# A change to a kernel

A Trainium2 kernel in raw Bass. Each change is traced through the code before it is run; then its result is given, and at the end why.

## The inputs

From the reference program:

~~~python
kernel_name = 'mk_adaln_d2_jaxref_r8_e86b7f'
~~~

The reference program's inputs, by name, type and shape:

~~~text
L0_attn_x: float32 [8, 1024, 128]
L0_attn_Wq: float32 [512, 128]
L0_attn_Wk: float32 [512, 128]
L0_attn_Wv: float32 [1024, 128]
L0_ffn_w_q: float32 [128, 2048]
L0_ffn_bn_gamma: float32 [2048]
L0_ffn_bn_beta: float32 [2048]
L0_ffn_keys: float32 [8, 32, 2, 128]
L0_ffn_down_embed: float32 [1024, 128]
L0_ffn_up_embed: float32 [1024, 128]
L0_c: float32 [8, 128]
L0_wmod: float32 [128, 768]
L1_attn_W_qkva: float32 [384, 128]
L1_attn_gamma: float32 [128]
L1_ffn_W_r: float32 [128, 128]
L1_ffn_W_k: float32 [128, 128]
L1_ffn_W_v: float32 [128, 128]
L1_ffn_mu_r: float32 [128]
L1_ffn_mu_k: float32 [128]
L1_c: float32 [8, 128]
L1_wmod: float32 [128, 768]
~~~

## The kernel

This version passes the check below. Parts that the changes do not touch are left out, as marked.

~~~python
from contextlib import ExitStack
import concourse.bass as bass
from concourse import mybir
P = 128
B, N, D = 8, 1024, 128
TB = N // P
TT = B * TB
H, R = 8, 64
G = 16
NK, TOPK = 32, 8
STEPS_LOOP = 79
LN_EPS, BN_EPS, NORM_EPS = 1e-5, 1e-5, 1e-12
# ... lines 13 to 18 left out
F16 = mybir.dt.float16
U16 = mybir.dt.uint16
U32 = mybir.dt.uint32
def spread(ap, axis, count):
    ap = ap.unsqueeze(axis)
    shape = list(ap.shape)
    shape[axis] = count
    return ap.broadcast_to(shape)
# ... lines 27 to 33 left out
def build_modulation(nc, tag, cT, wmod, small_ident, mod, last_gate, ones, banks):
    with ExitStack() as ctx:
        c_sb = ctx.enter_context(nc.sbuf_tensor(f"c_sb{tag}", [P, B], F32))
        w_sb = ctx.enter_context(nc.sbuf_tensor(f"wmod_sb{tag}", [P, 6 * D], F32))
        e_sb = ctx.enter_context(nc.sbuf_tensor(f"e_sb{tag}", [P, 3, B], F32))
        id_sb = ctx.enter_context(nc.sbuf_tensor(f"small_ident{tag}", [B, B], F32))
        pick = ctx.enter_context(nc.sbuf_tensor(f"pick{tag}", [B, B, P], F32))
        rows = ctx.enter_context(nc.sbuf_tensor(f"mod_rows{tag}", [B, 6 * D], F32))
# ... lines 42 to 50 left out
        steps = ctx.enter_context(nc.semaphore(f"mod_steps{tag}"))
        block = ctx.enter_context(nc.Block())
        def part(k):
            return slice(k * 384, (k + 1) * 384)
        @block.sync
        def _(sp):
            sp.dma_start(c_sb[:], cT).then_inc(loaded, 16)
            sp.dma_start(id_sb[:], small_ident).then_inc(loaded, 16)
            sp.dma_start(w_sb[:], wmod).then_inc(loaded, 16)
        @block.scalar
        def _(act):
            act.wait_ge(loaded, 48)
            nc.scalar.activation(e_sb[:, 0, :], c_sb[:], ACT.Exp, scale=-1.0).then_inc(exp_done, 1)
            for b in range(B):
                act.wait_ge(bank_full, 2 * b + 1)
                nc.scalar.activation(mod[:, 0:3, b, :], banks[b % 2][:, 0:384].rearrange("p (j d) -> p j d", j=3), ACT.Copy).then_inc(low_read, 1)
        @block.tensor
        def _(pe):
            pe.wait_ge(loaded, 48)
            pe.wait_ge(silu_ready, 1)
            for k in range(2):
                mm = nc.tensor.matmul(banks[0][0:B, k * 512:k * 512 + 384], e_sb[:, 1, :], w_sb[:, part(k)], start=True, stop=True)
            mm.then_inc(rows_full, 1)
            pe.wait_ge(rows_ready, 1)
            for b in range(B):
# ... lines 76 to 78 left out
                for k in range(2):
                    nc.tensor.matmul(banks[b % 2][:, k * 512:k * 512 + 384], pick[:, b, :], rows[:, part(k)], start=True, stop=True).then_inc(bank_full, 1)
        @block.vector
        def _(dve):
# ... lines 83 to 88 left out
            nc.vector.tensor_tensor(e_sb[:, 1, :], e_sb[:, 2, :], c_sb[:], ALU.mult).then_inc(silu_ready, 1)
# ... lines 90 to 109 left out
def build_attention(nc, x_dram, w_qk, wv, xt, mod, ident, ident_dram, half_neg, bank2, ring, obank, x_scratch):
    with ExitStack() as ctx:
        def sb(name, shape, dt=F32):
            return ctx.enter_context(nc.sbuf_tensor(name, shape, dt))
        def sem(name):
            return ctx.enter_context(nc.semaphore(name))
# ... lines 116 to 156 left out
        steps = sem("attn_steps")
        turns = sem("turns")
        primed = [hT_ready, lo_ready, v_ready, rows_maxed, neg_ready, *st_free, *o_read]
        def iteration_uses(b, h):
            g, last = b * H + h, b == B - 1
# ... lines 162 to 210 left out
        def _(sp):
            sp.dma_start(xt[:, 0:TB, :], x_dram[:, 0:TB, :]).then_inc(first_x_loaded, 16)
            sp.dma_start(w_qk_sb[:], w_qk).then_inc(w_loaded, 16)
            sp.dma_start(ident[:], ident_dram).then_inc(w_loaded, 16)
            sp.dma_start(wv_sb[:], wv).then_inc(w_loaded, 16)
            for b in range(1, B):
                sp.dma_start(xt[:, b * TB:(b + 1) * TB, :], x_dram[:, b * TB:(b + 1) * TB, :]).then_inc(x_loaded, 16)
            with sp.Fori(0, B) as b:
                sp.wait_ge(x_ready, b + 1)
                sp.dma_start(x_scratch[:, bass.ds(b * TB, TB), :], xt[:, bass.ds(b * TB, TB), :]).then_inc(x_stored, 16)
        @block.gpsimd
        def _(pool):
# ... lines 223 to 234 left out
            def body(b, first, last):
                for h in range(H):
                    g = b * H + h
                    for s in range(2 * TB):
# ... lines 239 to 242 left out
                        if not last and h == 4 and s == 1:
# ... lines 244 to 249 left out
        def _(act):
            def wait_full(b, at):
                act.wait_ge(ring_full[bank_of(at)], filled(b, at))
            def turned_h(b, ahead):
                for k in range(2):
                    at = located(b, "t", ahead, k)
                    wait_full(b, at)
                    nc.scalar.activation(hT[:, k * HALF:(k + 1) * HALF], ring[bank_of(at)][:], ACT.Copy).then_inc(hT_ready, 1)
            def q_and_k(b, h):
# ... lines 259 to 261 left out
                for k in range(2):
                    cols = slice(k * HALF, (k + 1) * HALF)
# ... lines 264 to 266 left out
                    nc.scalar.activation(q_hh[s][0:R, cols], bank[0:R, :], ACT.Copy).then_inc(hi_ready, 1)
                    nc.scalar.activation(k_hl[s][0:R, cols], bank[R:P, :], ACT.Copy).then_inc(hi_ready, 1)
                    nc.scalar.activation(q_hh[s][R:P, cols], bank[0:R, :], ACT.Copy).then_inc(hi_ready, 1)
            def v_out(b, h):
# ... lines 271 to 273 left out
                for k in range(2):
                    at = located(b, "v", h, k)
                    wait_full(b, at)
                    nc.scalar.activation(v_one[h % 2][:, 4 * k:4 * k + 4, 0:D], ring[bank_of(at)][:].rearrange("p (m d) -> p m d", m=4), ACT.Copy).then_inc(v_ready, 1)
            def negated_max(b, h):
                for k in range(2):
                    at = located(b, "r", h, k)
                    wait_full(b, at)
                    nc.scalar.activation(q_lm[h % 2][R:R + 1, k * HALF:(k + 1) * HALF], ring[bank_of(at)][0:1, :], ACT.Copy, scale=-1.0).then_inc(neg_ready, 1)
# ... lines 283 to 288 left out
            def body(b, first, last):
                for h in range(H):
                    more = not (last and h == H - 1)
                    for s in range(2 * TB):
# ... lines 293 to 297 left out
                        if s == 14 and h == H - 2 and not last:
                            turned_h(b, 1)
                    if not (last and h >= H - 2):
# ... lines 301 to 309 left out
        def _(dve):
# ... lines 311 to 318 left out
            def norm_step(link, n, src, dst, scale, shift, count, ready, before_dst=None):
                mean, total, var, rstd = (stats[:, j, :] for j in range(4))
                if n == 0:
                    nc.vector.sem_inc(turns, 1)
                    link(nc.vector.tensor_reduce(mean, src, AX.X, ALU.add))
                    link(nc.vector.tensor_scalar(mean, mean, 1.0 / D, None, ALU.mult))
                elif n == 1:
                    link(nc.vector.tensor_tensor(centred[:], src, spread(mean, 2, D), ALU.subtract))
                elif n == 2:
                    link(nc.vector.tensor_tensor(h_tok[:], centred[:], centred[:], ALU.mult))
                elif n == 3:
                    link(nc.vector.tensor_reduce(total, h_tok[:], AX.X, ALU.add))
                elif n == 4:
                    nc.vector.tensor_scalar(var, total, 1.0 / D, LN_EPS, ALU.mult, ALU.add).then_inc(var_ready, 1)
                elif n == 5:
                    dve.wait_ge(rstd_ready, count)
                    link(nc.vector.tensor_tensor(centred[:], centred[:], spread(rstd, 2, D), ALU.mult))
                elif n == 6:
                    link(nc.vector.tensor_tensor(centred[:], centred[:], scale, ALU.mult))
# ... lines 338 to 341 left out
            def tiles_of(b):
                return xt[:, bass.ds(b * TB, TB), :] if not isinstance(b, int) else xt[:, b * TB:(b + 1) * TB, :]
            def row(j, b):
                return spread(mod[:, j, bass.ds(b, 1), :].rearrange("p o d -> p (o d)"), 1, TB)
            def first_norm(link, n, b, count):
                norm_step(link, n, tiles_of(b), h_tok[:], row(1, b), row(0, b), count, h_ready)
            def second_norm(link, n, b, count):
                norm_step(link, n, tiles_of(b), tiles_of(b), row(4, b), row(3, b), count, h2_ready, (x_stored, 16 * b + 16))
            def q_and_k(b, h):
# ... lines 351 to 353 left out
                for k in range(2):
                    cols = slice(k * HALF, (k + 1) * HALF)
                    bank = ring[bank_of(located(b, "p", h, k))]
                    dve.wait_ge(hi_ready, 6 * g + 3 * k + 3)
                    nc.vector.tensor_tensor(q_lm[s][0:R, cols], bank[0:R, :], q_hh[s][0:R, cols].bitcast(F32), ALU.subtract).then_inc(lo_ready, 1)
                    nc.vector.tensor_tensor(k_hl[s][R:P, cols], bank[R:P, :], k_hl[s][0:R, cols].bitcast(F32), ALU.subtract).then_inc(lo_ready, 1)
# ... lines 360 to 372 left out
            def gather_output(link, g, h, half, j):
# ... lines 374 to 377 left out
                if h % H == 0:
                    out = nc.vector.tensor_scalar(acc[:, tile, :], o[:, 0:D], recip[:, tile:tile + 1], None, ALU.mult)
                else:
                    dve.wait_ge(o_read[j % 2], 2 * u + j // 2 + 1)
                    out = nc.vector.scalar_tensor_tensor(acc[:, tile, :], o[:, 0:D], recip[:, tile:tile + 1], acc[:, tile, :], ALU.mult, ALU.add)
                out.then_inc(o_read[j % 2], 1)
            def residual(link, b):
                for r in range(2):
                    dve.wait_ge(o_read[r], (b + 1) * (4 * H) + 1)
                link(nc.vector.tensor_tensor(acc[:], acc[:], row(2, b), ALU.mult))
                nc.vector.tensor_tensor(tiles_of(b), tiles_of(b), acc[:], ALU.add).then_inc(x_ready, 1)
                dve.wait_ge(x_ready, b + 1)
            def body(b, first, last, base):
                link = Chain(dve, steps, base)
                for h in range(H):
                    more = not (last and h == H - 1)
                    for s in range(2 * TB):
# ... lines 395 to 408 left out
                        if s >= 11 and h in (3, 4) and not last:
# ... lines 410 to 413 left out
                    if not (last and h >= H - 2):
                        q_and_k(b, h + 2)
                return link.n
            link = Chain(dve, steps, 0)
            dve.wait_ge(w_loaded, 48)
            link(nc.vector.tensor_copy(ident_r[:], ident[:]))
# ... lines 420 to 435 left out
            link = Chain(dve, steps, done)
# ... lines 437 to 443 left out
        def _(pe):
            pe.wait_ge(w_loaded, 48)
            pe.wait_ge(consts, 5)
            def take(b, at):
                if at >= 2:
                    sem_, count = released(b, at - 2)
                    pe.wait_ge(sem_, count + 1)
# ... lines 451 to 453 left out
            def turn_h(b, ahead):
                pe.wait_ge(h_ready, b + ahead + 1)
                for k in range(2):
                    at = located(b, "t", ahead, k)
                    bank = take(b, at)
                    for i in range(4):
                        mm = nc.tensor.transpose(bank[:, i * P:(i + 1) * P], h_tok[:, 4 * k + i, :], ident[:])
                    give(at, mm)
# ... lines 462 to 467 left out
            def v_of(b, h):
                for k in range(2):
                    at = located(b, "v", h, k)
                    bank = take(b, at)
                    for i in range(4):
                        t = 4 * k + i
                        mm = nc.tensor.matmul(bank[:, i * D:(i + 1) * D], hT[:, t * P:(t + 1) * P], wv_sb[:, h % H, :], start=True, stop=True)
                    give(at, mm)
# ... lines 476 to 483 left out
            def turn_max(b, h):
                pe.wait_ge(max_ready, b * H + h + 1)
                for k in range(2):
                    at = located(b, "r", h, k)
                    bank = take(b, at)
                    for i in range(4):
                        mm = nc.tensor.matmul(bank[0:1, i * P:(i + 1) * P], row_max[:, 4 * k + i:4 * k + i + 1], ident_r[:], start=True, stop=True)
                    give(at, mm)
            def scores(b, h, s):
# ... lines 493 to 498 left out
                keys, queries = slice(i * P, (i + 1) * P), slice(half * HALF, (half + 1) * HALF)
                nc.tensor.matmul(st[s % 4], k_hl[w][:, keys], q_hh[w][:, queries], start=True, stop=False)
                nc.tensor.matmul(st[s % 4], k_h1[w][:, keys], q_lm[w][:, queries], start=False, stop=True).then_inc(st_full[s % 4], 1)
            def products(g, h, half, i):
# ... lines 503 to 509 left out
                cols = slice(j * P, (j + 1) * P)
                for m in range(4 * (i % 2), 4 * (i % 2) + 4):
                    mm = nc.tensor.matmul(obank[j % 2][:, 0:D + 1], probs[:, half, m, cols], v_one[h % 2][:, m, :], start=(m == 0), stop=(m == TB - 1))
                if i % 2 == 1:
                    mm.then_inc(o_full[j % 2], 1)
            def body(b, first, last):
                for h in range(H):
                    more = not (last and h == H - 1)
                    for s in range(2 * TB):
# ... lines 519 to 528 left out
                        if s == 13 and h == H - 2 and not last:
                            turn_h(b, 1)
                    if not (last and h >= H - 2):
# ... lines 532 to 534 left out
            for i in range(TB):
                score_rows(0, 0, i)
            v_of(0, 0)
            turn_max(0, 0)
            q_and_k(0, 1, 0)
            batches(pe, body)
            for i in (6, 7):
                products(B * H - 1, H - 1, 0, i)
# ... lines 543 to 549 stand in the diff
            return ctx.enter_context(nc.sbuf_tensor(name, shape, dt))
        def sem(name):
            return ctx.enter_context(nc.semaphore(name))
        wq_sb = sb("pk_wq", [P, G, P])
        wqT = sb("pk_wqT", [P, G, D])
        keysT = sb("keysT", [P, G, NK])
        keys_s = sb("keys_scaled", [P, G, NK])
        gamma = sb("pk_gamma", [P, G])
# ... lines 558 to 564 left out
        experts_loaded = sem("pk_experts_loaded")
        consts_made = sem("pk_consts_made")
# ... lines 567 to 576 left out
        keys_ready = sem("pk_keys")
        bias_done = sem("pk_bias")
        tables_done = sem("pk_tables")
        steps = sem("pk_steps")
        block = ctx.enter_context(nc.Block())
        @block.sync
        def _(sp):
            for dst, src in ((wq_sb, "w_q"), (wqT, "w_qT"), (keysT, "keysT"), (gamma, "bn_gamma"), (beta, "bn_beta")):
# ... lines 585 to 598 stand in the diff
            nc.gpsimd.tensor_tensor(var[:, 2, :], var[:, 1, :], half_neg[:, 0:G], ALU.pow).then_inc(rstd_ready, 1)
        @block.vector
        def _(dve):
            link = Chain(dve, steps, 0)
            nc.vector.tensor_reduce(tile_sum[:], hc[:].rearrange("p t d -> p d t"), AX.X, ALU.add).then_inc(tile_sum_ready, 1)
            dve.wait_ge(sum_done, 1)
            nc.vector.tensor_scalar(mean_b[:], banks[0][:, 0:D], 1.0 / ntok, None, ALU.mult).then_inc(mean_ready, 1)
            dve.wait_ge(mean_ready, 1)
            for b in range(B):
                tiles = slice(b * TB, (b + 1) * TB)
                nc.vector.tensor_tensor(hc[:, tiles, :], hc[:, tiles, :], spread(mean_b[:], 1, TB), ALU.subtract).then_inc(hc_ready, 1)
            dve.wait_ge(sum_done, 2)
            link(nc.vector.tensor_scalar(mean_col[:], banks[1][:, 0:1], 1.0 / ntok, None, ALU.mult))
            dve.wait_ge(bias_done, 1)
            link(nc.vector.tensor_copy(sim_bias[:], wide[0:1, 512:1024]))
            dve.wait_ge(gram_done, 1)
            nc.vector.tensor_scalar(cov[:], banks[0][:, 0:D], 1.0 / ntok, None, ALU.mult).then_inc(cov_ready, 1)
            for k in range(4):
                groups = slice(4 * k, 4 * k + 4)
                dve.wait_ge(wc_full, k + 1)
                nc.vector.tensor_tensor(prod[:], banks[2 + k % 2][:].rearrange("p (g d) -> p g d", g=4), wqT[:, groups, :], ALU.mult).then_inc(wc_read, 1)
                dve.wait_ge(wc_read, k + 1)
                link(nc.vector.tensor_reduce(var[:, 0, groups], prod[:], AX.X, ALU.add))
            nc.vector.tensor_scalar(var[:, 1, :], var[:, 0, :], BN_EPS, None, ALU.add).then_inc(var_ready, 1)
            dve.wait_ge(rstd_ready, 1)
            link(nc.vector.tensor_tensor(var[:, 3, :], var[:, 2, :], gamma[:], ALU.mult))
# ... lines 625 to 631 stand in the diff
            nc.tensor.matmul(banks[0][:, 0:D], ones[:], tile_sum[:], start=True, stop=True).then_inc(sum_done, 1)
            nc.tensor.matmul(banks[1][:, 0:1], tile_sum[:], ones[:, 0:1], start=True, stop=True).then_inc(sum_done, 1)
            pe.wait_ge(loaded, 80)
            for g in range(G):
                mm = nc.tensor.matmul(wide[0:1, 512 + g * NK:512 + (g + 1) * NK], beta[:, g:g + 1], keysT[:, g, :], start=True, stop=True)
            mm.then_inc(bias_done, 1)
            pe.wait_ge(mean_ready, 1)
            for t in range(TT):
                if t % TB == 0:
                    pe.wait_ge(hc_ready, t // TB + 1)
                mm = nc.tensor.matmul(banks[0][:, 0:D], hc[:, t, :], hc[:, t, :], start=(t == 0), stop=(t == TT - 1))
            mm.then_inc(gram_done, 1)
            pe.wait_ge(cov_ready, 1)
            for k in range(4):
                if k >= 2:
                    pe.wait_ge(wc_read, k - 1)
                for g in range(4):
                    mm = nc.tensor.matmul(banks[2 + k % 2][:, g * D:(g + 1) * D], wq_sb[:, 4 * k + g, :], cov[:], start=True, stop=True)
                mm.then_inc(wc_full, 1)
            pe.wait_ge(keys_ready, 1)
            for g in range(G):
                mm = nc.tensor.matmul(wide[:, g * NK:(g + 1) * NK], wqT[:, g, :], keys_s[:, g, :], start=True, stop=True)
            mm.then_inc(tables_done, 1)
PAIRS = TT // 2
# ... lines 656 to 662 stand in the diff
        def sem(name):
            return ctx.enter_context(nc.semaphore(name))
        low_hot = sb("low_hot", [P, P, P], F16)
        hcT = sb("hcT", [P, 2 * P])
        hT = sb("pk_hT", [P, 2 * P])
        act_g = sb("act_g", [P, 8, 2 * P])
        z = sb("z", [P, 8, 2, P])
        sims = sb("sims", [P, 2, 2, H, NK])
        top = sb("top", [P, 2, 2 * H, TOPK])
        top_i = sb("top_i", [P, 2, 2 * H, TOPK], U16)
# ... lines 673 to 679 stand in the diff
        expd = sb("expd", [P, 2 * H, TOPK])
# ... lines 681 to 688 stand in the diff
        turns = sem("ex_turns")
        apart = sem("ex_apart")
        steps = sem("ex_steps")
        turned_h = sem("ex_turned_h")
        hT_ready = sem("ex_hT")
        sims_full = sem("ex_sims_full")
        sims_read = sem("ex_sims_read")
        less_max = sem("ex_less_max")
# ... lines 697 to 699 left out
        weights_ready = sem("ex_weights")
        turned = sem("ex_turned")
        ids_ready = sem("ex_ids")
        coarse_ready = sem("ex_coarse")
        fine_ready = sem("ex_fine")
        hots_ready = sem("ex_hots")
        g_full = sem("ex_g_full")
        g_ready = sem("ex_g_ready")
        w_full = sem("ex_w_full")
        z_ready = sem("ex_z")
        out_full = sem("ex_out_full")
        out_read = sem("ex_out_read")
        sim_bank = [banks[2], banks[3]]
        turn_bank, h_bank = banks[0], banks[1]
        block = ctx.enter_context(nc.Block())
        @block.sync
        def _(sp):
            sp.dma_start(x2[:], x_scratch).then_inc(x_back, 16)
            sp.wait_ge(x_back, 16)
        @block.scalar
        def _(act):
            def front(u):
                act.wait_ge(turned_h, u + 1)
                nc.scalar.activation(hcT[:], h_bank[:, 0:2 * P], ACT.Copy).then_inc(hT_ready, 1)
                nc.scalar.activation(hT[:], h_bank[:, 0:2 * P], ACT.Identity, bias=mean_col[:]).then_inc(hT_ready, 1)
                for q in range(2):
                    act.wait_ge(sims_full, 2 * u + q + 1)
                    nc.scalar.activation(sims[:, q].rearrange("p s h k -> p (s h k)"), sim_bank[q][:], ACT.Copy).then_inc(sims_read, 1)
            def exponentials(u):
                act.wait_ge(less_max, u + 1)
                nc.scalar.activation(expd[:], expd[:], ACT.Exp).then_inc(exp_done, 1)
                act.wait_ge(split_ready, u + 1)
                nc.scalar.activation(to_turn[:, 0:2, :], chosen_u[:, 1:3, :], ACT.Copy).then_inc(cast_done, 1)
# ... lines 733 to 740 stand in the diff
                    nc.scalar.activation(act_g[:, 4 * k:4 * k + 4, :], wide[k][:].rearrange("p (e t) -> p e t", e=4),
                                         ACT.Gelu_apprx_tanh).then_inc(g_ready, 1)
            def back(u):
                act.wait_ge(out_full, u + 1)
                nc.scalar.activation(hc[:, bass.ds(2 * u, 2), :], turn_bank[:, 0:256].rearrange("p (q d) -> p q d", q=2), ACT.Copy, scale=1.0 / W_SCALE).then_inc(out_read, 1)
            nc.scalar.sem_inc(out_read, 1)
            front(0)
            exponentials(0)
# ... lines 749 to 763 left out
        def _(dve):
            x_top, y_top = top[:, 0], top[:, 1]
            x_id, y_id = (top_i[:, s].rearrange("p g k -> p k g") for s in range(2))
            def front(u, base):
                link = Chain(dve, steps, base)
                dve.wait_ge(sims_read, 2 * u + 2)
                nc.vector.sem_inc(apart, 1)
                for q in range(2):
                    for s in range(2):
                        for h in range(H):
                            last = nc.vector.max(top[:, s, q * H + h, :], sims[:, q, s, h, :])
                link(last)
                nc.vector.sem_inc(apart, 1)
                for q in range(2):
                    for s in range(2):
                        for h in range(H):
                            nc.vector.max_index(top_i[:, s, q * H + h, :], top[:, s, q * H + h, :], sims[:, q, s, h, :])
                nc.vector.tensor_tensor(cand[:, :, 0:8], spread(x_top[:, :, 0], 2, 8), y_top, ALU.add)
                nc.vector.tensor_tensor(cand[:, :, 8:12], spread(x_top[:, :, 1], 2, 4), y_top[:, :, 0:4], ALU.add)
                nc.vector.tensor_tensor(cand[:, :, 12:16].rearrange("p g (a b) -> p g a b", a=2), spread(x_top[:, :, 2:4], 3, 2), spread(y_top[:, :, 0:2], 2, 2), ALU.add)
                link(nc.vector.tensor_tensor(cand[:, :, 16:20], x_top[:, :, 4:8], spread(y_top[:, :, 0], 2, 4), ALU.add))
                nc.vector.sem_inc(apart, 1)
                for g in range(2 * H):
                    nc.vector.max(best[:, g, :], cand[:, g, :])
                for at, a, n in ((0, 0, 8), (8, 1, 4), (12, 2, 2), (14, 3, 2)):
                    nc.vector.scalar_tensor_tensor(slot_ids[:, at:at + n, :], spread(x_id[:, a, :], 1, n), float(NK), y_id[:, 0:n, :], ALU.mult, ALU.add)
                link(nc.vector.scalar_tensor_tensor(slot_ids[:, 16:20, :], x_id[:, 4:8, :], float(NK), spread(y_id[:, 0, :], 1, 4), ALU.mult, ALU.add))
# ... lines 791 to 801 stand in the diff
                link.n += 1
                link(nc.vector.tensor_tensor(hot[:, 0:10], hot[:, 0:10], hot[:, 10:20], ALU.add))
                nc.vector.reciprocal(tot[:, 1, :], tot[:, 0, :]).then_inc(steps, 1)
                link.n += 1
                link(nc.vector.tensor_tensor(hot[:, 0:5], hot[:, 0:5], hot[:, 5:10], ALU.add))
                link(nc.vector.tensor_tensor(hot[:, 0:2], hot[:, 0:2], hot[:, 2:4], ALU.add))
                link(nc.vector.tensor_tensor(hot[:, 0], hot[:, 0], hot[:, 1], ALU.add))
                link(nc.vector.tensor_tensor(chosen_u[:, 0, :], hot[:, 0], hot[:, 4], ALU.add))
# ... lines 810 to 834 stand in the diff
                dve.wait_ge(g_ready, 2 * u + 2)
# ... lines 836 to 842 stand in the diff
            n_all = n_front + STEPS_HOTS
            with dve.Fori(0, PAIRS - 1) as u:
                base = u * n_all + n_front
                n = one_hots(u, base)
                assert n == STEPS_HOTS, n
                assert front(u + 1, base + n) == n_front
                weigh(u)
            one_hots(PAIRS - 1, (PAIRS - 1) * n_all + n_front)
            weigh(PAIRS - 1)
        @block.tensor
        def _(pe):
            def front(u):
                for q in range(2):
                    src = hc[:, 2 * u + q, :] if isinstance(u, int) else hc_stage[:, q, :]
                    mm = nc.tensor.transpose(h_bank[:, q * P:(q + 1) * P], src, ident[:])
                mm.then_inc(turned_h, 1)
# ... lines 859 to 861 left out
                for q in range(2):
                    nc.tensor.matmul(sim_bank[q][:], hcT[:, q * P:(q + 1) * P], w_eff[:], start=True, stop=False)
                    nc.tensor.matmul(sim_bank[q][:], ones[0:1, :], sim_bias[:], start=False, stop=True).then_inc(sims_full, 1)
            def activations(u):
                pe.wait_ge(hT_ready, 2 * u + 2)
                for k in range(2):
                    for e in range(4):
                        col = (4 * k + e) * P
                        mm = nc.tensor.matmul(wide[k][:, e * 2 * P:(e + 1) * 2 * P], downT[:, col:col + P], hT[:], start=True, stop=True)
                    mm.then_inc(g_full, 1)
            def turn(u):
                pe.wait_ge(weights_ready, u + 1)
                pe.wait_ge(cast_done, u + 1)
                if not (isinstance(u, int) and u == 0):
                    pe.wait_ge(out_read, u)
                for s in range(3):
                    mm = nc.tensor.transpose(turn_bank[:, s * P:(s + 1) * P], to_turn[:, s, :], ident[:])
                mm.then_inc(turned, 1)
            def expert_weights(u):
                pe.wait_ge(hots_ready, 2 * u + 2)
                pe.wait_ge(g_ready, 2 * u + 2)
# ... lines 883 to 897 stand in the diff
                    for e in range(8):
                        mm = nc.tensor.matmul(turn_bank[:, q * D:(q + 1) * D], z[:, e, q, :], up[:, e, :], start=(e == 0), stop=(e == 7))
                mm.then_inc(out_full, 1)
            front(0)
            turn(0)
            activations(0)
            front(1)
            with pe.Fori(0, PAIRS - 2) as u:
                expert_weights(u)
                turn(u + 1)
                pe.wait_ge(z_ready, 4 * u + 4)
# ... lines 909 to 919 left out
        def _(pool):
            with pool.Fori(1, PAIRS - 1) as u:
                pool.wait_ge(turned_h, u + 1)
                nc.gpsimd.sem_inc(turns, 1)
                nc.gpsimd.tensor_copy(hc_stage[:], hc[:, bass.ds(2 * u + 2, 2), :]).then_inc(stage_ready, 1)
STEPS_SECOND = 16
def build_second_layer(nc, a, xt, hc, gate0, mod, gate1, ident, half_neg, ring, obank, wide, out):
    with ExitStack() as ctx:
        def sb(name, shape, dt=F32):
            return ctx.enter_context(nc.sbuf_tensor(name, shape, dt))
        def sem(name):
            return ctx.enter_context(nc.semaphore(name))
# ... lines 932 to 956 left out
        steps = sem("l1_steps")
# ... lines 958 to 972 left out
        weights_ready = sem("l1_weights")
# ... lines 974 to 987 left out
        def half(k):
            return slice(k * HALF, (k + 1) * HALF)
        @block.sync
        def _(sp):
            sp.dma_start(w_qkva[:], a["w_qkva"]).then_inc(loaded, 16)
            sp.dma_start(w_rkv[:], a["w_rkv"]).then_inc(loaded, 16)
            sp.dma_start(cols[:, 0:3], a["cols"]).then_inc(loaded, 16)
            with sp.Fori(0, B) as b:
                sp.wait_ge(x_ready, b + 1)
                sp.dma_start(out[:, bass.ds(b * TB, TB), :], xt[:, bass.ds(b * TB, TB), :]).then_inc(stored, 16)
            sp.wait_ge(stored, 16 * B)
        @block.gpsimd
        def _(pool):
            def add_experts(b):
                tiles = bass.ds(b * TB, TB)
                gate = spread(gate0[:, bass.ds(b, 1), :].rearrange("p o d -> p (o d)"), 1, TB)
                nc.gpsimd.tensor_tensor(hc[:, tiles, :], hc[:, tiles, :], gate, ALU.mult).then_inc(experts_scaled, 1)
                pool.wait_ge(experts_scaled, b + 1)
                nc.gpsimd.tensor_tensor(xt[:, tiles, :], xt[:, tiles, :], hc[:, tiles, :], ALU.add).then_inc(experts_added, 1)
# ... lines 1007 to 1025 left out
        def _(act):
# ... lines 1027 to 1029 left out
            def shifted_h(b):
                for k in range(2):
                    act.wait_ge(mix_turned, 2 * b + k + 1)
                    nc.scalar.activation(shifted[:, 1 + k * HALF:1 + (k + 1) * HALF], mix_banks[k][:], ACT.Identity,
                                         bias=mod_col[:, 0:1], scale=mod_col[:, 1:2]).then_inc(shifted_ready, 1)
            def scan_inputs(b):
                for k in range(2):
                    act.wait_ge(scan_turned, 2 * b + k + 1)
                    nc.scalar.activation(xnT[:, half(k)], ring[0][:], ACT.Copy, scale=cols[:, 3:4]).then_inc(xnT_ready, 1)
# ... lines 1039 to 1063 left out
        def _(dve):
            def tiles_of(t, b):
                return t[:, bass.ds(b * TB, TB), :]
            def row(m, b):
                return spread(m[:, bass.ds(b, 1), :].rearrange("p o d -> p (o d)"), 1, TB)
            def centre(link, which, b):
                c, st, src = centred[which], stats[which], tiles_of(xt, b)
                nc.vector.sem_inc(apart, 1)
                link(nc.vector.tensor_reduce(st[:, 0, :], src, AX.X, ALU.add))
                link(nc.vector.tensor_scalar(st[:, 0, :], st[:, 0, :], 1.0 / D, None, ALU.mult))
                nc.vector.tensor_tensor(c[:], src, spread(st[:, 0, :], 2, D), ALU.subtract).then_inc(centred_ready[which], 1)
            def variance(link, which, b):
# ... lines 1076 to 1079 left out
                nc.vector.tensor_scalar(st[:, 2, :], st[:, 1, :], 1.0 / D, LN_EPS, ALU.mult, ALU.add).then_inc(var_ready, 1)
            def centre_mix(link, b):
                nc.vector.tensor_copy(mod_col[:], mod_cols[:, bass.ds(b, 1), :].rearrange("p o c -> p (o c)")).then_inc(steps, 1)
                link.n += 1
                centre(link, "mix", b)
            def mix_h(b):
                dve.wait_ge(rstd_ready, 3 * b + 3)
                nc.vector.tensor_tensor(h_tok["mix"][:], centred["mix"][:], spread(stats["mix"][:, 3, :], 2, D), ALU.mult).then_inc(mix_h_ready, 1)
            def scan_h(link, b):
                c, h = centred["scan"], h_tok["scan"]
                dve.wait_ge(rstd_ready, 3 * b + 1)
                link(nc.vector.tensor_tensor(c[:], c[:], spread(stats["scan"][:, 3, :], 2, D), ALU.mult))
                link(nc.vector.tensor_tensor(c[:], c[:], row(mod[:, 1], b), ALU.mult))
                link(nc.vector.tensor_tensor(h[:], c[:], row(mod[:, 0], b), ALU.add))
                link(nc.vector.tensor_tensor(c[:], h[:], h[:], ALU.mult))
                nc.vector.tensor_reduce(norms[:, 0, :], c[:], AX.X, ALU.add).then_inc(var_ready, 1)
            def unit_h(link, b):
# ... lines 1097 to 1100 left out
                nc.vector.tensor_tensor(h[:], h[:], spread(norms[:, 3, :], 2, D), ALU.mult).then_inc(scan_h_ready, 1)
            def scan(link, b):
                for k in range(2):
                    dve.wait_ge(decay_ready, 2 * b + k + 1)
                    link(nc.vector.tensor_tensor_scan(scanned[:, half(k)], decay[:, half(k)], wide[1][:, half(k)], 0.0 if k == 0 else scanned[:, HALF - 1:HALF], ALU.mult, ALU.add))
                    nc.vector.tensor_tensor(y[:, half(k)], scanned[:, half(k)], wide[0][:, half(k)], ALU.mult).then_inc(y_ready, 1)
            def add_back(b, which, full, banks, gate, read):
                for k in range(2):
                    tiles = slice(4 * k, 4 * k + 4)
                    dve.wait_ge(full, 2 * b + k + 1)
                    nc.vector.tensor_tensor(centred[which][:, tiles, :], banks[k][:].rearrange("p (t d) -> p t d", t=4), row(gate, b)[:, tiles, :], ALU.mult).then_inc(read, 1)
                dve.wait_ge(read, 2 * b + 2)
                return nc.vector.tensor_tensor(tiles_of(xt, b), tiles_of(xt, b), centred[which][:], ALU.add)
            def scan_out(link, b):
                link(add_back(b, "scan", y_back, [ring[0], ring[0]], mod[:, 2], y_read))
            def gated_v(b):
                for k in range(2):
                    dve.wait_ge(v_full, 2 * b + k + 1)
                    nc.vector.tensor_tensor(rgate[:, half(k)], rgate[:, half(k)], mix_banks[k][:], ALU.mult).then_inc(rv_ready, 1)
# ... lines 1120 to 1125 left out
            nc.vector.tensor_scalar(cols[:, 3:4], cols[:, 0:1], float(D) ** 0.5, None, ALU.mult).then_inc(consts, 1)
            for i in range(2):
                nc.vector.tensor_scalar(w_now[:, i], w_rkv[:, i], cols[:, 1 + i:2 + i], None, ALU.mult).then_inc(weights_ready, 1)
            dve.wait_ge(weights_ready, 2)
            nc.vector.tensor_tensor(w_prev[:], w_rkv[:, 0:2], w_now[:], ALU.subtract).then_inc(weights_ready, 1)
# ... lines 1131 to 1134 left out
            link = Chain(dve, steps, 0)
# ... lines 1136 to 1143 left out
            with dve.Fori(1, B) as b:
                link = Chain(dve, steps, done + (b - 1) * STEPS_SECOND)
# ... lines 1146 to 1158 left out
            link = Chain(dve, steps, done + (B - 1) * STEPS_SECOND)
# ... lines 1160 to 1165 left out
        def _(pe):
            def turn(bank, src, tiles):
                for i, t in enumerate(tiles):
                    mm = nc.tensor.transpose(bank[:, i * P:(i + 1) * P], src(t), ident[:])
                return mm
# ... lines 1171 to 1180 left out
            def scan_products(b):
                for k in range(2):
# ... lines 1183 to 1185 left out
                    for j, bank in ((1, wide[1][:, half(k)]), (0, wide[0][:, half(k)]), (2, obank[0][:])):
                        mm = nc.tensor.matmul(bank, w_qkva[:, j * D:(j + 1) * D], xnT[:, half(k)], start=True, stop=True)
                    mm.then_inc(qkva_full, 1)
# ... lines 1189 to 1213 left out
            for n, bank in enumerate([ring[0], ring[1], obank[0], obank[1]]):
                for i in range(4):
                    mm = nc.tensor.transpose(bank[:, i * P:(i + 1) * P], mod[:, 3 + i % 2, 2 * n + i // 2, :], ident[:])
                mm.then_inc(mod_turned, 1)
            pe.wait_ge(loaded, 48)
            pe.wait_ge(mod_cols_ready, 4)
            pe.wait_ge(weights_ready, 3)
# ... lines 1221 to 1235 left out
def build(nc, args, out):
    with ExitStack() as ctx:
        def sb(name, shape, dt=F32):
            return ctx.enter_context(nc.sbuf_tensor(name, shape, dt))
        bank2 = [ctx.enter_context(nc.psum_tensor(f"bank2_{i}", [P, N], F32)) for i in range(2)]
        ring = [ctx.enter_context(nc.psum_tensor(f"ring{i}", [P, 512], F32)) for i in range(2)]
        obank = [ctx.enter_context(nc.psum_tensor(f"obank{i}", [P, 512], F32)) for i in range(2)]
        xt = sb("xt", [P, TT, D])
        gate0 = sb("gate0", [P, B, D])
        ident = sb("ident_sb", [P, P])
        ones = sb("ones", [P, P])
        half_neg = sb("half_neg", [P, TT])
        w_eff = sb("w_eff", [P, G * NK])
        sim_bias = sb("sim_bias", [1, G * NK])
        mean_col = sb("mean_col", [P, 1])
        banks = ring + obank
        with nc.sbuf_tensor("mod0", [P, 5, B, D], F32) as mod:
            build_modulation(nc, 0, args["c0"], args["wmod0"], args["ident"][0:B, 0:B], mod, gate0, ones, bank2)
            build_attention(nc, args["x"], args["w_qk"], args["wv"], xt, mod, ident, args["ident"], half_neg,
                            bank2, ring, obank, out)
        x2 = ctx.enter_context(nc.sbuf_tensor("x2", [P, TT, D], F32))
# ... lines 1257 to 1272 stand in the diff
        build_second_layer(nc, args, x2, xt, gate0, mod, gate1, ident, half_neg, ring, obank, bank2, out)
def kernel(**inputs):
    import numpy as np
    import concourse.bacc as bacc
    from concourse import mybir
    from concourse.bass_utils import run_bass_kernel_spmd as run
    a = {k: np.asarray(v) for k, v in inputs.items()}
    lay = {
        "x": a["L0_attn_x"].reshape(64, 128, 128).transpose(1, 0, 2),
        "w_qk": np.concatenate([a["L0_attn_Wq"].reshape(8, 64, 128), a["L0_attn_Wk"].reshape(8, 64, 128)], axis=1).transpose(2, 0, 1),
# ... lines 1283 to 1287 left out
        "w_qkva": a["L1_attn_W_qkva"].T,
        "w_rkv": np.stack([a["L1_ffn_W_r"].T, a["L1_ffn_W_k"].T, a["L1_ffn_W_v"].T], axis=1),
        "cols": np.stack([a["L1_attn_gamma"], a["L1_ffn_mu_r"], a["L1_ffn_mu_k"]], axis=1),
        "w_q": a["L0_ffn_w_q"].reshape(128, 16, 128),
        "w_qT": a["L0_ffn_w_q"].reshape(128, 16, 128).transpose(2, 1, 0),
        "keysT": a["L0_ffn_keys"].transpose(3, 2, 0, 1).reshape(128, 16, 32),
        "bn_gamma": a["L0_ffn_bn_gamma"].reshape(16, 128).T,
        "bn_beta": a["L0_ffn_bn_beta"].reshape(16, 128).T,
# ... lines 1296 to 1302 stand in the diff
    arrays, args = {}, {}
    for name, v in lay.items():
        v = np.ascontiguousarray(v)
        arrays[f"in_{name}"] = v
        args[name] = nc.dram_tensor(f"in_{name}", v.shape, mybir.dt.from_np(v.dtype), kind="ExternalInput").ap()
    out = nc.dram_tensor("out_x", (128, 64, 128), mybir.dt.float32, kind="ExternalOutput").ap()
    build(nc, args, out)
    r = run(nc, [arrays], core_ids=[0])
    return r.results[0]["out_x"].transpose(1, 0, 2).reshape(8, 1024, 128)
~~~

## The check

Each version is built for the chip and then run in the instruction-level simulator with its race detector on. The run must end, and the outputs must be finite and agree with the reference within bounds. A version can fail by a data race, a semaphore race, a deadlock, NaN or inf, wrong values, a read of memory that it has not written, or a refusal by the build. The simulator fills memory that was never written with NaN and refuses most reads of bytes that still belong to an earlier tile. The race detector takes semaphore waits and drains, with what follows from them, as order. Queue order serves between TensorE's matmuls and transposes, except in the row-tile case below; on another engine it does not order a compute instruction's write after an earlier compute instruction's read, whatever the distance. It also counts as data races, when nothing orders them, two engines on one PSUM bank and 32-partition quadrant, reads included; two matmuls from different row tiles of one tiling mode into one bank and quadrant; and two Pool instructions in which different Q7 cores both read or both write the same 16 partitions, the cores being counted from each operand's start partition. A wait on an engine's compute instruction covers its earlier compute instructions. Most reads of SBUF or PSUM bytes last written under another tensor's name are refused, padding included.

## Change 1, to the kernel above

~~~diff
--- before.py
+++ after.py
@@ -543,7 +543,7 @@
             for i in range(TB):
                 products(B * H - 1, H - 1, 1, i)
 def build_product_key_table(nc, a, hc, ones, half_neg, ident, banks, wide, w_eff, sim_bias, mean_col,
-                            expert_loads, count, half_mask, low_iota, high_iota, slot_iota, mask_w):
+                            expert_loads, count, low_iota, high_iota, slot_iota):
     ntok = TT * P
     with ExitStack() as ctx:
         def sb(name, shape, dt=F32):
@@ -585,14 +585,13 @@
                 sp.dma_start(dst[:], a[src]).then_inc(loaded, 16)
             for dst, src in expert_loads:
                 sp.dma_start(dst[:], a[src]).then_inc(experts_loaded, 16)
-            sp.wait_ge(experts_loaded, 64)
+            sp.wait_ge(experts_loaded, 48)
         @block.scalar
         def _(act):
-            act.wait_ge(experts_loaded, 64)
+            act.wait_ge(experts_loaded, 48)
             nc.scalar.activation(low_iota[:], count[:], ACT.Copy).then_inc(consts_made, 1)
-            nc.scalar.activation(high_iota[:], spread(count[:, 0:8], 2, 2), ACT.Copy).then_inc(consts_made, 1)
+            nc.scalar.activation(high_iota[:], count[:, 0:8], ACT.Copy).then_inc(consts_made, 1)
             nc.scalar.activation(slot_iota[:], spread(count[:, 0:SLOTS], 2, P), ACT.Copy).then_inc(consts_made, 1)
-            nc.scalar.activation(mask_w[:], half_mask[:], ACT.Copy, scale=W_SCALE).then_inc(consts_made, 1)
         @block.gpsimd
         def _(pool):
             pool.wait_ge(var_ready, 1)
@@ -625,7 +624,7 @@
             nc.vector.tensor_tensor(keys_s[:], keysT[:], spread(var[:, 3, :], 2, NK), ALU.mult).then_inc(keys_ready, 1)
             dve.wait_ge(tables_done, 1)
             link(nc.vector.tensor_copy(w_eff[:], wide[:, 0:512]))
-            dve.wait_ge(consts_made, 4)
+            dve.wait_ge(consts_made, 3)
         @block.tensor
         def _(pe):
             pe.wait_ge(tile_sum_ready, 1)
@@ -656,7 +655,7 @@
 STEPS_HOTS = 1
 SLOTS = 20
 W_SCALE = 32768.0
-def build_experts(nc, x2, x_scratch, hc, ident, ones, banks, wide, w_eff, sim_bias, mean_col, low_iota, high_iota, slot_iota, mask_w, downT, up):
+def build_experts(nc, x2, x_scratch, hc, ident, ones, banks, wide, w_eff, sim_bias, mean_col, low_iota, high_iota, slot_iota, downT, up):
     with ExitStack() as ctx:
         def sb(name, shape, dt=F32):
             return ctx.enter_context(nc.sbuf_tensor(name, shape, dt))
@@ -673,7 +672,7 @@
         cand = sb("cand", [P, 2 * H, SLOTS])
         slot_ids = sb("slot_ids", [P, SLOTS, 2 * H], F16)
         best = sb("best", [P, 2 * H, TOPK])
-        best_i = sb("best_i", [P, TOPK, 2 * H], U16)
+        best_i = sb("best_i", [P, 2, TOPK, H], U16)
         hot = sb("hot", [P, SLOTS, P], F16)
         chosen_u = sb("chosen_u", [P, 3, P], U32)
         to_turn = sb("to_turn", [P, 3, P])
@@ -681,8 +680,8 @@
         tot = sb("tot", [P, 2, 2 * H])
         ids = sb("ids", [P, 2, P, 2], F16)
         parts = sb("parts", [P, 2, P, 2], F16)
-        high_hot = sb("high_hot", [P, P, 8, 2], F16)
-        value_hot = sb("value_hot", [P, P, 2, 16], F16)
+        high_hot = sb("high_hot", [P, P, 8], F16)
+        value_hot = sb("value_hot", [P, P, 2, 8], F16)
         hc_stage = sb("hc_stage", [P, 2, D])
         stage_ready = sem("ex_stage")
         x_back = sem("ex_x_back")
@@ -733,8 +732,7 @@
             def turned_ids(u):
                 act.wait_ge(turned, u + 1)
                 nc.scalar.activation(ids[:], spread(turn_bank[:, 0:256].rearrange("p (s t) -> p s t", s=2), 3, 2), ACT.Copy).then_inc(ids_ready, 1)
-                for q in range(2):
-                    nc.scalar.activation(parts[:, 0, :, q], turn_bank[:, 256:384], ACT.Copy, scale=mask_w[:, q:q + 1]).then_inc(coarse_ready, 1)
+                nc.scalar.activation(parts[:, 0], spread(turn_bank[:, 256:384], 2, 2), ACT.Copy, scale=W_SCALE).then_inc(coarse_ready, 1)
             def activations(u):
                 for k in range(2):
                     act.wait_ge(g_full, 2 * u + k + 1)
@@ -791,11 +789,11 @@
                 nc.vector.tensor_tensor(expd[:], best[:], spread(best[:, :, 0], 2, TOPK), ALU.subtract).then_inc(less_max, 1)
                 nc.vector.sem_inc(apart, 1)
                 for g in range(2 * H):
-                    last = nc.vector.max_index(best_i[:, :, g], best[:, g, :], cand[:, g, :])
+                    last = nc.vector.max_index(best_i[:, g // H, :, g % H], best[:, g, :], cand[:, g, :])
                 link(last)
-                link(nc.vector.tensor_tensor(hot[:], spread(best_i[:].rearrange("p k g -> p (k g)"), 1, SLOTS), slot_iota[:], ALU.is_equal))
-                hot4 = hot[:].rearrange("p s (k g) -> p s k g", k=TOPK)
-                link(nc.vector.tensor_tensor(hot4, hot4, spread(slot_ids[:], 2, TOPK), ALU.mult))
+                link(nc.vector.tensor_tensor(hot[:], spread(best_i[:].rearrange("p q k h -> p (q k h)"), 1, SLOTS), slot_iota[:], ALU.is_equal))
+                hot4 = hot[:].rearrange("p s (q k h) -> p (s q) k h", q=2, k=TOPK)
+                link(nc.vector.tensor_tensor(hot4, hot4, spread(slot_ids[:].rearrange("p s (q h) -> p (s q) h", q=2), 2, TOPK), ALU.mult))
                 dve.wait_ge(exp_done, u + 1)
                 nc.vector.sem_inc(apart, 1)
                 nc.vector.tensor_reduce(tot[:, 0, :], expd[:], AX.X, ALU.add).then_inc(steps, 1)
@@ -810,25 +808,24 @@
                 nc.vector.tensor_scalar(chosen_u[:, 1, :], chosen_u[:, 0, :], 127, None, ALU.bitwise_and).then_inc(steps, 1)
                 link.n += 1
                 nc.vector.tensor_scalar(chosen_u[:, 2, :], chosen_u[:, 0, :], 7, None, ALU.logical_shift_right).then_inc(split_ready, 1)
-                nc.vector.tensor_tensor(to_turn[:, 2, :].rearrange("p (k g) -> p g k", g=2 * H), expd[:],
-                                        spread(tot[:, 1, :], 2, TOPK), ALU.mult).then_inc(weights_ready, 1)
+                nc.vector.tensor_tensor(to_turn[:, 2, :].rearrange("p (q k h) -> p q h k", q=2, k=TOPK), expd[:].rearrange("p (q h) k -> p q h k", q=2),
+                                        spread(tot[:, 1, :].rearrange("p (q h) -> p q h", q=2), 3, TOPK), ALU.mult).then_inc(weights_ready, 1)
                 return link.n
             def one_hots(u, base):
                 link = Chain(dve, steps, base)
                 dve.wait_ge(ids_ready, u + 1)
                 nc.vector.tensor_tensor(low_hot[:].rearrange("p t (m j) -> p t m j", j=2), spread(ids[:, 0], 2, P // 2),
                                         spread(low_iota[:].rearrange("p (m j) -> p m j", j=2), 1, P), ALU.is_equal).then_inc(hots_ready, 1)
-                nc.vector.tensor_tensor(high_hot[:], spread(ids[:, 1], 2, 8), spread(high_iota[:], 1, P), ALU.is_equal).then_inc(steps, 1)
+                nc.vector.tensor_tensor(high_hot[:].rearrange("p t (m j) -> p t m j", j=2), spread(ids[:, 1], 2, 4),
+                                        spread(high_iota[:].rearrange("p (m j) -> p m j", j=2), 1, P), ALU.is_equal).then_inc(steps, 1)
                 link.n += 1
-                dve.wait_ge(coarse_ready, 2 * u + 2)
-                for q in range(2):
-                    nc.vector.scalar_tensor_tensor(parts[:, 1, :, q], turn_bank[:, 256:384], mask_w[:, q:q + 1], parts[:, 0, :, q],
-                                                   ALU.mult, ALU.subtract).then_inc(fine_ready, 1)
-                dve.wait_ge(fine_ready, 2 * u + 2)
+                dve.wait_ge(coarse_ready, u + 1)
+                nc.vector.scalar_tensor_tensor(parts[:, 1], spread(turn_bank[:, 256:384], 2, 2), W_SCALE, parts[:, 0], ALU.mult, ALU.subtract).then_inc(fine_ready, 1)
+                dve.wait_ge(fine_ready, u + 1)
                 dve.wait_ge(steps, base + link.n)
                 for part in range(2):
-                    last = nc.vector.tensor_tensor(value_hot[:, :, part, :].rearrange("p t (e q) -> p t e q", q=2), high_hot[:],
-                                                   spread(parts[:, part], 2, 8), ALU.mult)
+                    last = nc.vector.tensor_tensor(value_hot[:, :, part, :].rearrange("p t (m j) -> p t m j", j=2),
+                                                   high_hot[:].rearrange("p t (m j) -> p t m j", j=2), spread(parts[:, part], 2, 4), ALU.mult)
                 last.then_inc(hots_ready, 1)
                 return link.n
             def weigh(u):
@@ -836,7 +833,7 @@
                 for k in range(4):
                     dve.wait_ge(w_full, 4 * u + k + 1)
                     tok = slice(32 * k, 32 * k + 32)
-                    w = wide[k // 2][:, 512 * (k % 2):512 * (k % 2) + 512].rearrange("p (t e q) -> p q e t", q=2, e=8)
+                    w = wide[k // 2][:, 512 * (k % 2):512 * (k % 2) + 512].rearrange("p (t q e) -> p q e t", q=2, e=8)
                     nc.vector.tensor_tensor(z[:, :, :, tok].rearrange("p e q t -> p q e t"), w,
                                             act_g[:].rearrange("p e (q t) -> p q e t", q=2)[:, :, :, tok], ALU.mult).then_inc(z_ready, 1)
             n_front = front(0, 0)
@@ -883,15 +880,17 @@
                 for t in range(P):
                     col = 512 * (t // 32 % 2) + 16 * (t % 32)
                     for part in range(2):
-                        mm = nc.tensor.matmul(wide[t // 64][:, col:col + 16], low_hot[:, t, :], value_hot[:, t, part, :],
-                                              start=(part == 0), stop=(part == 1))
+                        for q in range(2):
+                            rows, out = slice(64 * q, 64 * q + 64), slice(col + 8 * q, col + 8 * q + 8)
+                            mm = nc.tensor.matmul(wide[t // 64][:, out], low_hot[rows, t, :], value_hot[rows, t, part, :],
+                                                  start=(part == 0), stop=(part == 1))
                     if t % 32 == 31:
                         mm.then_inc(w_full, 1)
             def combine(u):
                 pe.wait_ge(z_ready, 4 * u + 4)
                 if not (isinstance(u, int) and u == PAIRS - 1):
-                    pe.wait_ge(coarse_ready, 2 * u + 4)
-                    pe.wait_ge(fine_ready, 2 * u + 4)
+                    pe.wait_ge(coarse_ready, u + 2)
+                    pe.wait_ge(fine_ready, u + 2)
                 else:
                     pe.wait_ge(out_read, u + 1)
                 for q in range(2):
@@ -1257,16 +1256,15 @@
         with ExitStack() as experts:
             def ex(name, shape, dt=F32):
                 return experts.enter_context(nc.sbuf_tensor(name, shape, dt))
-            count, half_mask = ex("count", [P, P]), ex("half_mask", [P, 2])
+            count = ex("count", [P, P])
             low_iota = ex("low_iota", [P, P], F16)
-            high_iota = ex("high_iota", [P, 8, 2], F16)
+            high_iota = ex("high_iota", [P, 8], F16)
             slot_iota = ex("slot_iota", [P, SLOTS, P], F16)
-            mask_w = ex("mask_w", [P, 2])
             downT, up = ex("downT", [P, 8 * D]), ex("up", [P, 8, D])
-            loads = ((count, "count"), (half_mask, "half_mask"), (downT, "downT"), (up, "up"))
+            loads = ((count, "count"), (downT, "downT"), (up, "up"))
             build_product_key_table(nc, args, xt, ones, half_neg, ident, banks, bank2[0], w_eff, sim_bias, mean_col,
-                                    loads, count, half_mask, low_iota, high_iota, slot_iota, mask_w)
-            build_experts(nc, x2, out, xt, ident, ones, banks, bank2, w_eff, sim_bias, mean_col, low_iota, high_iota, slot_iota, mask_w, downT, up)
+                                    loads, count, low_iota, high_iota, slot_iota)
+            build_experts(nc, x2, out, xt, ident, ones, banks, bank2, w_eff, sim_bias, mean_col, low_iota, high_iota, slot_iota, downT, up)
         mod = sb("mod1", [P, 5, B, D])
         gate1 = sb("gate1", [P, B, D])
         build_modulation(nc, 1, args["c1"], args["wmod1"], args["ident"][0:B, 0:B], mod, gate1, None, bank2)
@@ -1296,7 +1294,6 @@
         "downT": a["L0_ffn_down_embed"].T,
         "up": a["L0_ffn_up_embed"].reshape(8, 128, 128).transpose(1, 0, 2),
         "count": np.broadcast_to(np.arange(128, dtype=np.float32), (128, 128)),
-        "half_mask": np.tile(np.kron(np.eye(2, dtype=np.float32), np.ones((8, 1), np.float32)), (8, 1)),
         "ident": np.eye(128, dtype=np.float32),
     }
     nc = bacc.Bacc("TRN2", target_bir_lowering=False, num_devices=1)
~~~

### Trace

1. The hunks in order.
- `build_product_key_table` signature: `half_mask` and `mask_w` go.
- `experts_loaded` waits: 64 becomes 48. `high_iota` is written from `count[:, 0:8]`, and the `mask_w` activation goes.
- `consts_made` wait: 4 becomes 3.
- `build_experts` signature: `mask_w` goes.
- `best_i` becomes [P, 2, TOPK, H]. `high_hot` becomes [P, P, 8] and `value_hot` [P, P, 2, 8].
- `turned_ids`: one activation into `parts[:, 0]`, so `coarse_ready` rises by 1 per pair.
- `front` on Vector: `best_i`, `hot`, `hot4` and `slot_ids` take the order (q k h).
- `to_turn[:, 2, :]` takes the order (q k h). In `one_hots`, new views for `high_hot`, one `fine_ready` increment, and a smaller `value_hot`.
- `weigh`: `wide` is read as (t q e).
- `expert_weights`: two matmuls per part, over partitions 0..63 and 64..127. `combine` waits for `u + 2`.
- `build`: buffers and loads. `kernel`: `half_mask` goes.

2. Loads and constants. `loads` has three entries, each incrementing `experts_loaded` by 16, so 48 is the total and full count. `consts_made` is incremented by `low_iota`, `high_iota` and `slot_iota`: 3, as waited. `high_iota` [P, 8] takes `count[:, 0:8]` [P, 8] in the same shape. These counts close. No printed line still uses `mask_w` or `half_mask`.

3. Does the (q k h) order stay consistent? `best_i[:, g // H, :, g % H]` puts g = 9, k = 2 at 1*64 + 2*8 + 1 = 81. `hot` is compared over the same flat order. `hot4` has stride 128 for s and 64 for q, so (s q) merges to 40 steps of 64, then k at 8 and h at 1. `slot_ids` has strides 16 and 8, so (s q) merges to 40 steps of 8 and then h. Both sides are [P, 40, 8, 8]. `chosen_u[:, 0, 81]` therefore holds the id of q = 1, k = 2, h = 1. The weights go to `to_turn` at q*64 + k*8 + h, with `expd` viewed as [P, 2, 8, 8] and `tot` spread to the same shape. All three rows agree, with at most three free dimensions each. After the transposes, partitions 0..63 hold the slots of q = 0 and 64..127 those of q = 1, which is the split the new matmuls use.

4. Do `coarse_ready` and `fine_ready` close? Pair 0: one activation gives `coarse_ready` 1, and `one_hots(0)` waits for 1. One scalar_tensor_tensor gives `fine_ready` 1, waited as 1. At u = 30, a middle trip near the end, the waits are for 31 and 31 increments exist. `combine(u)` waits for `u + 2`, meaning pair u + 1 has finished reading `turn_bank` columns 256:384 before `combine` writes that bank. For u = 0 that is 2, matching one increment per pair. The last pair takes the `out_read` branch. The operands are legal too: `turn_bank` is the one PSUM tensor input of that instruction, and `parts[:, 1]` is [P, 128, 2] in fp16 SBUF.

5. `high_hot` and `value_hot`. `high_hot` viewed as [P, 128, 4, 2] is compared with `spread(ids[:, 1], 2, 4)` [P, 128, 4, 2] and `high_iota` spread to the same. `value_hot[:, :, part, :]` viewed the same way has steps 16, 2, 1. The wait on `steps` covers `high_hot` and `fine_ready` covers `parts[:, 1]`; `coarse_ready` covers `parts[:, 0]`. All elements 0..7 are written before `hots_ready`. Closed.

6. Output columns. Token t writes col + 8q .. col + 8q + 7 with col = 512*(t // 32 % 2) + 16*(t % 32). t = 0: 0..7 and 8..15. t = 31: 496..503 and 504..511. t = 127: 512 + 496 + 8 = 1016..1023 of `wide[1]`. `weigh` reads "(t q e)", which is the same address. No matmul crosses a bank of 512 columns.

7. Row tiles. Question: may the q = 0 and q = 1 matmuls follow each other without a wait? At t = 0, part = 0, q = 0 the operands are `low_hot[0:64, 0, :]` and `value_hot[0:64, 0, 0, :]`: K = 64 starting at partition 0, output 128 partitions of `wide[0]`, first bank, columns 0..7. At q = 1 the operands start at partition 64 with K = 64, output 128 partitions of the same bank, columns 8..15. The Trainium skill's TensorE page says the array row comes from where the operands start in SBUF, so these are two row tiles of one 64-row mode. Its PSUM page says different row tiles may not access one PSUM bank at the same time and that software has to synchronise them; disjoint columns do not help. The four quadrants are the same for both.

8. Does anything order them? The only increment in the loop is `mm.then_inc(w_full, 1)` at t % 32 == 31, and no `pe.wait_ge` stands between the matmuls in the loop. The check excludes queue order across row tiles. So the first pair of matmuls is already an unordered conflict, and it repeats for every token and part. The old code had one K = 128 matmul here, so no such pair existed. This one does not close.

9. Accumulation flags, a separate question. The order at t = 0 is: part 0 q 0 start, part 0 q 1 start, part 1 q 0 no start, part 1 q 1 no start. By the Trainium skill's PSUM page, a `first_mm` matmul clears the written bits of the whole 2 KiB bank in the quadrants written. The second start clears the bits of columns 0..7. Part 1 q 0 then finds them clear and overwrites, so columns 0..7 keep only the fine residue and lose the coarse weight. For q = 1 no start intervenes, so coarse plus fine is summed. Half of the tokens would get nearly zero expert weights: finite and wrong.

10. Remaining places. `combine` and the read in `weigh` keep K = 128 operands and the `w_full` counts 4u + k + 1. Lines between `expert_weights` uses are left out in part, but the conflict lies wholly in printed lines.

11. Weighing. Two faults stand. The row-tile conflict is met at the first token's first two matmuls on every schedule, and the race detector names it during the run. On a chip the lost coarse part would show only when outputs are compared. The forecast is a PSUM bank race between the q = 0 and q = 1 matmuls in `expert_weights`, with wrong values behind it.

Verdict before the run: it fails with a data race (chance of passing: 3 in 100).

### Result

The version failed with a data race.

~~~text
PsumBankConflict: PSUM bank conflict (core 0): PE WRITE(bank2_0) and the earlier PE WRITE(bank2_0) both use PSUM bank 0, partitions 0-31, and nothing orders them: the earlier instruction is PE instruction #8540 and engine PE is only synchronized with PE instructions through #8535. PSUM collision: two Tensor Engine matmuls from different row tiles (stationary operands at SBUF partitions 0 and 64, tiling mode 64x128) write the same PSUM bank quadrant (partitions 0-127 and 0-127) without ordering. The PE array runs different row tiles of one tiling mode concurrently; on trn2 this is NRT error 1004 (PSUM_COLLISION) at 4 or more fp32 columns per matmul and silently wrong sums at 1-2 columns.
Prior Instruction I-10674 :  PE Matmult wait:S[ex_g_ready]>=R[PE_tmp_10670] out=[dt.float32@bank2_0_set:[[1024, 128], [1, 8]]] in=[dt.float16@value_hot_set:[[2048, 64], [1, 8]], dt.float16@low_hot_set:[[16384, 64], [1, 128]]] start_tensor_calc=True stop_tensor_calc=False tile_size=(64, 128) tile_position=(0, 0) 
Current Instruction I-10675 :  PE Matmult out=[dt.float32@bank2_0_set+8:[[1024, 128], [1, 8]]] in=[dt.float16@value_hot_set+131072:[[2048, 64], [1, 8]], dt.float16@low_hot_set+1048576:[[16384, 64], [1, 128]]] start_tensor_calc=True stop_tensor_calc=False tile_size=(64, 128) tile_position=(64, 0) 
~~~

## Trying a fix

Steps 7 and 8 hold: I-10674 and I-10675 are the q = 0 and q = 1 matmuls of token 0, tiles (0, 0) and (64, 0), both in bank 0 of `bank2_0`. Separate banks per q also cure step 9's lost sum; `weigh` must follow the new layout.

~~~diff
--- before.py
+++ after.py
@@ -832,9 +832,9 @@
                 dve.wait_ge(g_ready, 2 * u + 2)
                 for k in range(4):
-                    dve.wait_ge(w_full, 4 * u + k + 1)
-                    tok = slice(32 * k, 32 * k + 32)
-                    w = wide[k // 2][:, 512 * (k % 2):512 * (k % 2) + 512].rearrange("p (t q e) -> p q e t", q=2, e=8)
-                    nc.vector.tensor_tensor(z[:, :, :, tok].rearrange("p e q t -> p q e t"), w,
-                                            act_g[:].rearrange("p e (q t) -> p q e t", q=2)[:, :, :, tok], ALU.mult).then_inc(z_ready, 1)
+                    part, q = k // 2, k % 2
+                    dve.wait_ge(w_full, 4 * u + 2 * part + 2)
+                    w = wide[q][:, 512 * part:512 * part + 512].rearrange("p (t e) -> p e t", e=8)
+                    nc.vector.tensor_tensor(z[:, :, q, 64 * part:64 * part + 64], w,
+                                            act_g[:, :, q * P + 64 * part:q * P + 64 * part + 64], ALU.mult).then_inc(z_ready, 1)
             n_front = front(0, 0)
             n_all = n_front + STEPS_HOTS
@@ -879,9 +879,9 @@
                 pe.wait_ge(g_ready, 2 * u + 2)
                 for t in range(P):
-                    col = 512 * (t // 32 % 2) + 16 * (t % 32)
+                    out = slice(8 * t, 8 * t + 8)
                     for part in range(2):
                         for q in range(2):
-                            rows, out = slice(64 * q, 64 * q + 64), slice(col + 8 * q, col + 8 * q + 8)
-                            mm = nc.tensor.matmul(wide[t // 64][:, out], low_hot[rows, t, :], value_hot[rows, t, part, :],
+                            rows = slice(64 * q, 64 * q + 64)
+                            mm = nc.tensor.matmul(wide[q][:, out], low_hot[rows, t, :], value_hot[rows, t, part, :],
                                                   start=(part == 0), stop=(part == 1))
                     if t % 32 == 31:
~~~

Row tile 0 now writes only `wide[0]` and row tile 64 only `wide[1]`, so no bank is shared and neither start flag reaches the other sum. Each bank holds 64 tokens; reads wait for `w_full` 4u + 2 or 4u + 4, after its last write. Token 127 ends at column 1023, and both semaphores still rise four times per pair. The remaining risk is whether the increment on a q = 1 matmul covers q = 0, and left-out waits. Chance of passing: 88 in 100.

The patched version passed the check.

The pass confirms that both row tiles can run without a wait between them when each writes its own PSUM tensor, and that the values agree; the patched version was not run on a chip. The patch cures the conflict and the lost sum, and the smaller one-hots stay. It gives up an overlap: the first read in `weigh` waits for 64 tokens instead of 32. The new layout and the new wait counts passed together, so neither is proven alone.

## Why change 1 failed

The deciding rule is that queue order does not order different row tiles of one tiling mode that write one bank and quadrant. The check states it, and so does the Trainium skill's PSUM page. Before the change, one matmul over all 128 partitions did each part, so there was only one row tile.

The fault is real on a chip too: the PSUM page gives error 1004 at 4 or more fp32 columns per matmul, and these have 8.

The trace in hindsight. Steps 7 and 8 decided it.

Step 4 is false in "At u = 30, a middle trip near the end": PAIRS is 64 // 2 = 32, and `dve.Fori(0, PAIRS - 1)` makes u = 30 its last trip. Its counts stand.

Step 10 is false in "`combine` and the read in `weigh` keep K = 128 operands": `weigh` is a Vector multiply with no contraction; only `combine` has K = 128.

Step 9's second fault follows from the PSUM page, but the failing run stopped before it could show. The patched version lacks it, since no other start falls in that bank between a token's two parts. The failing result settles the row-tile doubt only.

To carry over. When one K = 128 matmul is split into two over partitions 0..63 and 64..127, check that no two row tiles write the same PSUM bank and quadrant without a wait between them; a bank for each row tile is one way. Check too that no other group's `start=True` in the same bank and quadrant falls between a group's first and last matmul.
